# A change to a kernel

A Trainium2 kernel in raw Bass. Each change is traced through the code before it is run; then its result is given, and at the end why.

## The inputs

The reference program's inputs, by name, type and shape:

~~~text
x: float32 [8192, 128]
adj: float32 [8192, 8192]
L0_gnn_W: float32 [128, 128]
L0_gnn_B: float32 [128]
L0_ffn_gate_w: float32 [128, 16]
L0_ffn_gate_b: float32 [16]
L0_ffn_w1: float32 [16, 128, 256]
L0_ffn_b1: float32 [16, 256]
L0_ffn_w2: float32 [16, 256, 128]
L0_ffn_b2: float32 [16, 128]
L0_ffn_gamma: float32 [128]
L0_ffn_beta: float32 [128]
~~~

## The kernel

This version passes the check below.

~~~python
import concourse.bass as bass
from concourse import mybir
from contextlib import ExitStack
F32 = mybir.dt.float32
I32 = mybir.dt.int32
U32 = mybir.dt.uint32
ALU = mybir.AluOpType
ACT = mybir.ActivationFunctionType
AX = mybir.AxisListType
P = 128
EPS = 1e-5
TINY = 1e-18
RSQRT_BITS = 1597463007.0
RSQRT_STEPS = 3
def gnn_moe_kernel(nc, x, adj, gnn_w, gnn_b, gate_w, gate_b, w1, b1, w2, b2, gamma, beta, out):
    N, D = x.shape
    E, _, F = w1.shape
    FT = F // P
    K = 2
    TB = 4
    ROWS = TB * P
    GROUPS = N // ROWS
    JC = 1024
    CHUNKS = N // JC
    RING = 4
    PAIRS = JC // (2 * P)
    PPG = CHUNKS * PAIRS
    WSLOTS = 2
    HALF = TB // 2
    REGION = N + P
    TILES = K * N // P + E
    SPARE = E * REGION
    U = 4
    assert TILES % U == 0
    adj_v = adj.rearrange("(g b p) j -> p g b j", b=TB, p=P)
    out_v = out.rearrange("(g b p) d -> p g b d", b=TB, p=P)
    x_v = x.rearrange("(t p) d -> p t d", p=P)
    rows_in = nc.dram_tensor("rows_in", [SPARE + E * P, D], F32).ap()
    rows_out = nc.dram_tensor("rows_out", [TILES * P, D], F32).ap()
    results_v = rows_out.rearrange("(n u p) d -> p n u d", u=U, p=P)
    ctx = ExitStack()
    with ctx:
        def sb(name, shape, dt=F32):
            return ctx.enter_context(nc.sbuf_tensor(name, shape, dt))
        def sem(name):
            return ctx.enter_context(nc.semaphore(name))
        chunk = sb("chunk", [P, RING, TB, JC])
        wT = sb("wT", [P, WSLOTS, 2 * ROWS])
        msg = sb("msg", [P, N // P, D])
        xs = sb("xs", [P, N // P, D])
        w1s = sb("w1s", [P, E, F])
        w2s = sb("w2s", [P, FT, E, D])
        b1_bc = sb("b1_bc", [P, E, F])
        b2_bc = sb("b2_bc", [P, E, D])
        gws = sb("gws", [P, E])
        wgs = sb("wgs", [P, D])
        bg_bc = sb("bg_bc", [P, D])
        gb_bc = sb("gb_bc", [P, E])
        gamma_bc = sb("gamma_bc", [P, D])
        beta_bc = sb("beta_bc", [P, D])
        ident = sb("ident", [P, P])
        ones = sb("ones", [P, P])
        before = sb("before", [P, P])
        tiny = sb("tiny", [P, 1])
        minus2 = sb("minus2", [P, 1])
        zeros = sb("zeros", [P, D])
        pool_carrier = sb("pool_carrier", [1, 3])
        carrier = sb("carrier", [1, 2])
        iota_e = sb("iota_e", [P, E])
        region0 = sb("region0", [P, E])
        y = sb("y", [P, TB, D])
        yT = sb("yT", [P, ROWS])
        accT = yT
        stats = sb("stats", [P, TB, 6])
        mv = sb("mv", [P, N // P, 2])
        rstd = sb("rstd", [P, N // P])
        var = sb("var", [P, TB])
        nt = sb("nt", [P, TB])
        rs = sb("rs", [P, TB])
        logits = sb("logits", [P, TB, E])
        top8 = sb("top8", [P, TB, 8])
        idx8 = sb("idx8", [P, TB, 8], U32)
        idxf = sb("idxf", [P, TB, K])
        dv = sb("dv", [P, TB])
        ed = sb("ed", [P, TB])
        share = sb("share", [P, N // P, K])
        hot = sb("hot", [P, K, TB, E])
        both = sb("both", [P, TB, E])
        rank = sb("rank", [P, TB, E])
        picked = sb("picked", [P, K, TB, E])
        rowf = sb("rowf", [P, K, TB])
        row_now = sb("row_now", [P, K, TB], I32)
        row_all = sb("row_all", [P, GROUPS, K * TB])
        nexts = sb("nexts", [P, E])
        ends = sb("ends", [1, E], I32)
        count = sb("count", [P, E])
        tiles_of = sb("tiles_of", [P, E])
        tiles_to = [sb(f"tiles_to{i}", [P, E]) for i in range(2)]
        steps128 = sb("steps128", [P, N // P])
        tile_no = sb("tile_no", [1, TILES])
        mv_now = sb("mv_now", [P, TB, 2])
        w_tab = sb("w_tab", [1, TILES], I32)
        r_tab = sb("r_tab", [1, TILES], I32)
        ring = chunk[:, :, :, :].rearrange("p r b j -> p (r b j)")
        rin = ring[:, 0:U * D].rearrange("p (u d) -> p u d", u=U)
        rT = ring[:, 512:512 + U * P].rearrange("p (u d) -> p u d", u=U)
        hs = ring[:, 1024:1024 + U * F].rearrange("p (u f) -> p u f", u=U)
        hT = ring[:, 2048:2048 + U * F].rearrange("p (u f) -> p u f", u=U)
        ro = ring[:, 3072:3072 + U * D].rearrange("p (u d) -> p u d", u=U)
        back = [ring[:, 4096 + i * 1024:5120 + i * 1024].rearrange("p (k d) -> p k d", k=K * TB) for i in range(2)]
        zs = [ring[:, i:i + ROWS].rearrange("p (b d) -> p b d", b=TB) for i in (6144, 8192)]
        fin = [ring[:, 6656 + i * ROWS:6656 + (i + 1) * ROWS].rearrange("p (b d) -> p b d", b=TB) for i in range(2)]
        row_back = [ring[:, 7680 + i * K * TB:7680 + (i + 1) * K * TB].bitcast(I32) for i in range(2)]
        moved = ring[:, 13312:13312 + GROUPS * K * TB * (E - 1)].rearrange("p (r e) -> p r e", e=E - 1)
        move = ring[:, 15360:15360 + GROUPS * K * TB]
        many = ring[0:1, 8192:8192 + TILES * E].rearrange("p (t e) -> p t e", e=E)
        tile_e = ring[0:1, 11264:11264 + TILES]
        tile_s = ring[0:1, 11456:11456 + TILES]
        over = ring[:, 12288:12288 + E * (N // P)].rearrange("p (e k) -> p e k", e=E)
        tp = [ctx.enter_context(nc.psum_tensor(f"tp{i}", [P, 2 * ROWS], F32)) for i in range(2)]
        acc = ctx.enter_context(nc.psum_tensor("acc", [P, ROWS], F32))
        sp_ = [ctx.enter_context(nc.psum_tensor(f"spare{i}", [P, ROWS], F32)) for i in range(2)]
        misc = ctx.enter_context(nc.psum_tensor("misc", [P, ROWS], F32))
        bank_x = [tp[0][:, 0:ROWS], tp[1][:, 0:ROWS], acc[:, :], sp_[0][:, :]]
        bank_y = [tp[0][:, ROWS:2 * ROWS], tp[1][:, ROWS:2 * ROWS], misc[:, :], sp_[1][:, :]]
        loaded = [sem(f"chunk_loaded{i}") for i in range(RING)]
        weights_in = sem("weights_in")
        x_in = sem("x_in")
        masked = sem("masked")
        logged = sem("logged")
        inverted = sem("inverted")
        squared = sem("squared")
        turned = sem("turned")
        weighted = sem("weighted")
        added = sem("added")
        accT_out = sem("accT_out")
        blank = sem("blank")
        zeros_ok = sem("zeros_ok")
        const_ok = sem("const_ok")
        vec = sem("vector_step")
        ln_ready = sem("ln_ready")
        misc_full = sem("misc_full")
        misc_read = sem("misc_read")
        hot_ready = sem("hot_ready")
        diff_ready = sem("diff_ready")
        exp_ready = sem("exp_ready")
        rows_ready = sem("rows_ready")
        carried = sem("carried")
        scattered = sem("scattered")
        y_free = sem("y_free")
        table_ready = sem("table_ready")
        spare_zero = sem("spare_zero")
        padded = sem("padded")
        all_in = sem("all_in")
        rin_full = [sem(f"rin_full{u}") for u in range(U)]
        rin_turned = sem("rin_turned")
        rT_ready = sem("rT_ready")
        hid_full = sem("hid_full")
        hs_ready = sem("hs_ready")
        hid_turned = sem("hid_turned")
        hT_ready = sem("hT_ready")
        o_full = sem("o_full")
        ro_ready = sem("ro_ready")
        ro_out = sem("ro_out")
        ro_free = sem("ro_free")
        idx_ready = sem("idx_ready")
        back_in = [sem(f"back_in{i}") for i in range(2)]
        fin_ready = sem("fin_ready")
        fin_free = sem("fin_free")
        stored = [sem(f"stored{i}") for i in range(2)]
        block = ctx.enter_context(nc.Block())
        W_DMAS = 9
        POOL_CONSTS = 8
        CONSTS = POOL_CONSTS + 2
        MISC = 4
        SETUP_MISC = 2
        def row(t):
            return t.rearrange("(a d) -> a d", a=1).partition_broadcast(P)
        @block.sync
        def _(sp):
            sp.dma_start(xs[:, :, :], x_v).then_inc(x_in, 16)
            def load(g, c):
                sp.dma_start(chunk[:, c % RING, :, :],
                             adj_v[:, g, :, c * JC:(c + 1) * JC]).then_inc(loaded[c % RING], 16)
            sp.dma_start(wgs[:, :], gnn_w).then_inc(x_in, 16)
            sp.dma_start(bg_bc[:, :], row(gnn_b)).then_inc(x_in, 16)
            for c in range(RING):
                load(0, c)
            for dst, src in ((gws[:, :], gate_w),
                             (gb_bc[:, :], row(gate_b)),
                             (w1s[:, :, :], w1.rearrange("e h f -> h e f")),
                             (w2s[:, 0, :, :], w2[:, 0:P, :].rearrange("e f h -> f e h")),
                             (w2s[:, 1, :, :], w2[:, P:2 * P, :].rearrange("e f h -> f e h")),
                             (b1_bc[:, :, :].rearrange("p e f -> p (e f)"), row(b1.rearrange("e f -> (e f)"))),
                             (b2_bc[:, :, :].rearrange("p e d -> p (e d)"), row(b2.rearrange("e d -> (e d)"))),
                             (gamma_bc[:, :], row(gamma)),
                             (beta_bc[:, :], row(beta))):
                sp.dma_start(dst, src).then_inc(weights_in, 16)
            def group(g, last):
                for c in range(CHUNKS):
                    if last and c + RING >= CHUNKS:
                        break
                    sp.wait_ge(turned, (g * CHUNKS + c + 1) * PAIRS)
                    n = c + RING
                    load(g + n // CHUNKS, n % CHUNKS)
            with sp.Fori(0, GROUPS - 1) as g:
                group(g, False)
            group(GROUPS - 1, True)
            sp.wait_ge(table_ready, 1)
            sp.wait_ge(all_in, 1)
            with sp.Fori(0, TILES // U) as n:
                for u in range(U):
                    r = sp.value_load(r_tab[0:1, bass.ds(n * U + u, 1)], min_val=0, max_val=SPARE + (E - 1) * P)
                    sp.wait_ge(rin_turned, n * U + u + 1)
                    sp.dma_start(rin[:, u, :], rows_in[bass.ds(r, P), :]).then_inc(rin_full[u], 16)
            sp.sem_inc(fin_free, 2)
            with sp.Fori(0, GROUPS // 2) as n:
                for i in range(2):
                    sp.wait_ge(fin_ready, 2 * n + i + 1)
                    sp.dma_start(out_v[:, 2 * n + i, :, :], fin[i]).then_inc(stored[i], 16)
                for i in range(2):
                    sp.wait_ge(stored[i], (n + 1) * 16)
                    sp.sem_inc(fin_free, 1)
            for i in range(2):
                sp.wait_ge(stored[i], GROUPS // 2 * 16)
        @block.gpsimd
        def _(pool):
            pool.memset(ident[:, :], 0.0).then_inc(blank, 1)
            pool.memset(before[:, :], 1.0).then_inc(blank, 1)
            pool.memset(ones[:, :], 1.0).then_inc(const_ok, 1)
            pool.memset(tiny[:, :], TINY).then_inc(const_ok, 1)
            pool.memset(zeros[:, :], 0.0).then_inc(zeros_ok, 1)
            pool.memset(pool_carrier[:, :], 0.0).then_inc(zeros_ok, 1)
            pool.iota(iota_e[:, :], pattern=[[1, E]], base=0, channel_multiplier=0,
                      allow_small_or_imprecise_dtypes=True).then_inc(const_ok, 1)
            pool.iota(region0[:, :], pattern=[[REGION, E]], base=0, channel_multiplier=0,
                      allow_small_or_imprecise_dtypes=True).then_inc(const_ok, 1)
            pool.iota(steps128[:, :], pattern=[[P, N // P]], base=0, channel_multiplier=0,
                      allow_small_or_imprecise_dtypes=True).then_inc(const_ok, 1)
            pool.iota(tile_no[:, :], pattern=[[1, TILES]], base=0, channel_multiplier=0,
                      allow_small_or_imprecise_dtypes=True).then_inc(const_ok, 1)
            pool.wait_ge(blank, 2)
            pool.affine_select(out=ident[:, :], in_=ident[:, :], compare_op=ALU.not_equal, fill=1.0,
                               base=0, pattern=[[-1, P]], channel_multiplier=1).then_inc(const_ok, 1)
            pool.affine_select(out=before[:, :], in_=before[:, :], compare_op=ALU.is_gt, fill=0.0,
                               base=0, pattern=[[1, P]], channel_multiplier=-1).then_inc(const_ok, 1)
            pool.wait_ge(zeros_ok, 2)
            for e in range(E):
                pool.dma_start(rows_in[SPARE + e * P:SPARE + (e + 1) * P, :], zeros[:, :]).then_inc(spare_zero, 16)
            def carry():
                pool.tensor_tensor(pool_carrier[0:1, 0:1], pool_carrier[0:1, 1:2], pool_carrier[0:1, 2:3],
                                   ALU.mult).then_inc(carried, 1)
            pool.sem_inc(y_free, 1)
            pool.sem_inc(carried, 1)
            with pool.Fori(0, GROUPS) as g:
                pool.wait_ge(carried, g + 1)
                pool.wait_ge(rows_ready, g + 1)
                carry()
                for k in range(K):
                    for b in range(TB):
                        pool.indirect_dma_start(
                            rows_in, bass.IndirectOffsetOnAxis(row_now[:, k, b:b + 1].bitcast(U32), 0),
                            y[:, b, :], None).then_inc(scattered, 16)
                pool.wait_ge(scattered, (g + 1) * K * TB * 16)
                pool.sem_inc(y_free, 1)
            pool.wait_ge(table_ready, 1)
            with pool.Fori(0, E) as e:
                end = pool.value_load(ends[0:1, bass.ds(e, 1)], min_val=0, max_val=SPARE - P)
                pool.dma_start(rows_in[bass.ds(end, P), :], zeros[:, :]).then_inc(padded, 16)
            pool.wait_ge(padded, E * 16)
            pool.wait_ge(spare_zero, E * 16)
            pool.sem_inc(all_in, 1)
            pool.sem_inc(ro_free, 1)
            with pool.Fori(0, TILES // U) as n:
                pool.wait_ge(ro_ready, (n + 1) * U)
                pool.dma_start(results_v[:, bass.ds(n, 1), :, :].rearrange("p a u d -> p (a u) d"),
                               ro).then_inc(ro_out, 16)
                pool.wait_ge(ro_out, (n + 1) * 16)
                pool.sem_inc(ro_free, 1)
            with pool.Fori(0, GROUPS // 2) as n:
                for i in range(2):
                    pool.wait_ge(carried, GROUPS + 2 * n + i + 1)
                    pool.wait_ge(idx_ready, 2 * n + i + 1)
                    carry()
                    for kb in range(K * TB):
                        pool.indirect_dma_start(
                            back[i][:, kb, :], None, rows_out,
                            bass.IndirectOffsetOnAxis(row_back[i][:, kb:kb + 1].bitcast(U32), 0)).then_inc(back_in[i], 16)
        @block.scalar
        def _(act):
            act.preload_act_table_set("natural_log_exp_and_others")
            act.sem_inc(weighted, 2)
            act.wait_ge(const_ok, CONSTS)
            def half(c, hb):
                return chunk[:, c % RING, hb * HALF:(hb + 1) * HALF, :]
            def log_half(g, c, hb):
                act.wait_ge(masked, (g * CHUNKS + c) * 2 + hb + 1)
                act.activation(half(c, hb), half(c, hb), ACT.Ln, bias=tiny[:, 0:1]).then_inc(logged, 1)
            def invert_half(g, c, hb):
                act.wait_ge(logged, (g * CHUNKS + c) * 2 + hb + 1)
                act.activation(half(c, hb), half(c, hb), ACT.Exp, scale=-1.0).then_inc(inverted, 1)
            def weigh(g, m):
                act.wait_ge(turned, g * PPG + m + 1)
                act.wait_ge(added, g * PPG + m + 1)
                act.activation(wT[:, m % WSLOTS, :], tp[m % 2][:, :], ACT.Exp, bias=minus2[:, 0:1],
                               scale=-2.0).then_inc(weighted, 1)
            def soften(g):
                act.wait_ge(diff_ready, g + 1)
                act.activation(ed[:, :], dv[:, :], ACT.Exp).then_inc(exp_ready, 1)
            def group(g, gate, last):
                for m in range(PPG):
                    c, k = divmod(m, PAIRS)
                    weigh(g, m)
                    n = c + 2
                    if not (last and n >= CHUNKS):
                        (log_half if k < 2 else invert_half)(g + n // CHUNKS, n % CHUNKS, k % 2)
                    if gate and m == 9:
                        soften(g - 1)
            for c in range(2):
                for hb in range(2):
                    log_half(0, c, hb)
                for hb in range(2):
                    invert_half(0, c, hb)
            group(0, False, False)
            with act.Fori(1, GROUPS - 1) as g:
                group(g, True, False)
            group(GROUPS - 1, True, True)
            soften(GROUPS - 1)
            with act.Fori(0, TILES // U) as n:
                for u in range(U):
                    act.wait_ge(rin_turned, U + n * U + u + 1)
                    act.activation(rT[:, u, :], bank_x[u][:, 0:P], ACT.Copy).then_inc(rT_ready, 1)
                for u in range(U):
                    act.wait_ge(hid_turned, n * U + u + 1)
                    act.activation(hT[:, u, :], bank_x[u][:, P:P + F], ACT.Relu).then_inc(hT_ready, 1)
        @block.vector
        def _(dve):
            steps = [0]
            def plain_next():
                dve.tensor_copy(carrier[0:1, 1:2], carrier[0:1, 0:1])
            def link(ins, base, plain=False):
                steps[0] += 1
                ins.then_inc(vec, 1)
                dve.wait_ge(vec, base + steps[0])
                if plain:
                    plain_next()
            def half(c, hb):
                return chunk[:, c % RING, hb * HALF:(hb + 1) * HALF, :]
            def mask_half(g, c, hb):
                if hb == 0:
                    dve.wait_ge(loaded[c % RING], (g * (CHUNKS // RING) + c // RING + 1) * 16)
                dve.scalar_tensor_tensor(out=half(c, hb), in0=half(c, hb), scalar=1.0, in1=half(c, hb),
                                         op0=ALU.is_lt, op1=ALU.mult).then_inc(masked, 1)
            def square_half(g, c, hb):
                dve.wait_ge(inverted, (g * CHUNKS + c) * 2 + hb + 1)
                dve.scalar_tensor_tensor(out=half(c, hb), in0=half(c, hb), scalar=2.0, in1=half(c, hb),
                                         op0=ALU.subtract, op1=ALU.mult).then_inc(squared, 1)
            def rows_norm(src, dst, base, last_inc=None):
                plain_next()
                for b in range(TB):
                    ins = dve.bn_stats(stats[:, b, :], src[:, b, :])
                link(ins, base, plain=True)
                for b in range(TB):
                    ins = dve.bn_aggr(mv_now[:, b, :], stats[:, b, :])
                link(ins, base)
                link(dve.tensor_scalar(var[:, :], mv_now[:, :, 1], EPS, None, ALU.add), base)
                link(dve.tensor_scalar(rs[:, :].bitcast(I32), var[:, :].bitcast(I32), -0.5, RSQRT_BITS,
                                       ALU.mult, ALU.add), base)
                for _ in range(RSQRT_STEPS):
                    link(dve.tensor_tensor(nt[:, :], rs[:, :], rs[:, :], ALU.mult), base)
                    link(dve.tensor_tensor(nt[:, :], nt[:, :], var[:, :], ALU.mult), base)
                    link(dve.tensor_scalar(nt[:, :], nt[:, :], -0.5, 1.5, ALU.mult, ALU.add), base)
                    link(dve.tensor_tensor(rs[:, :], rs[:, :], nt[:, :], ALU.mult), base)
                ins = normalise(src, dst, mv_now, rs)
                if last_inc is None:
                    link(ins, base)
                else:
                    ins.then_inc(last_inc, 1)
            def normalise(src, dst, mvs, rss):
                for b in range(TB):
                    ins = dve.tensor_scalar(dst[:, b, :], src[:, b, :], mvs[:, b, 0:1], rss[:, b:b + 1],
                                            ALU.subtract, ALU.mult)
                return ins
            def blocks(t, g):
                return t[:, bass.ds(g * TB, TB), :] if len(t.shape) == 3 else t[:, bass.ds(g * TB, TB)]
            dve.memset(minus2[:, :], -2.0).then_inc(const_ok, 1)
            dve.memset(carrier[:, :], 0.0).then_inc(const_ok, 1)
            dve.wait_ge(const_ok, CONSTS)
            for hb in range(2):
                mask_half(0, 0, hb)
            dve.sem_inc(misc_read, 1)
            dve.wait_ge(x_in, 3 * 16)
            NORM_STEPS = 4 + 4 * RSQRT_STEPS
            with dve.Fori(0, GROUPS) as g:
                base = g * NORM_STEPS
                steps[0] = 0
                rows_norm(blocks(xs, g), y, base, ln_ready)
                dve.wait_ge(misc_full, g * SETUP_MISC + 1)
                dve.tensor_copy(yT[:, :], misc[:, :]).then_inc(misc_read, 1)
                dve.wait_ge(misc_full, g * SETUP_MISC + 2)
                dve.tensor_tensor(blocks(msg, g), misc[:, :].rearrange("p (b d) -> p b d", b=TB),
                                  bg_bc[:, :].unsqueeze(1).to_broadcast([P, TB, D]), ALU.add).then_inc(misc_read, 1)
            for c in range(1, 3):
                for hb in range(2):
                    mask_half(0, c, hb)
            for hb in range(2):
                square_half(0, 0, hb)
            dve.wait_ge(weights_in, W_DMAS * 16)
            SETUP_ALL = GROUPS * NORM_STEPS
            GATE_STEPS = 10
            dve.tensor_copy(nexts[:, :], region0[:, :]).then_inc(vec, 1)
            dve.wait_ge(vec, SETUP_ALL + 1)
            def spread(t, shape):
                return t.to_broadcast(shape)
            def gate_sum(g):
                dve.wait_ge(added, (g + 1) * PPG + WSLOTS)
                dve.tensor_copy(accT[:, :], acc[:, :]).then_inc(accT_out, 1)
            def gate_base(g):
                return SETUP_ALL + 1 + g * (NORM_STEPS + GATE_STEPS)
            def gate_rows(g):
                base = gate_base(g)
                steps[0] = 0
                dve.wait_ge(misc_full, SETUP_MISC * GROUPS + g * MISC + 1)
                dve.tensor_tensor(blocks(xs, g), misc[:, :].rearrange("p (b d) -> p b d", b=TB),
                                  blocks(xs, g), ALU.add).then_inc(misc_read, 1)
                dve.wait_ge(misc_read, 1 + SETUP_MISC * GROUPS + g * MISC + 1)
                dve.wait_ge(y_free, g + 1)
                rows_norm(blocks(xs, g), y, base, ln_ready)
                dve.tensor_copy(blocks(mv, g), mv_now[:, :, :])
                dve.tensor_copy(blocks(rstd, g), rs[:, :])
            def gate_turn(g):
                dve.wait_ge(misc_full, SETUP_MISC * GROUPS + g * MISC + 2)
                dve.tensor_copy(yT[:, :], misc[:, :]).then_inc(misc_read, 1)
            def gate_choose(g):
                base = gate_base(g)
                results = SETUP_MISC * GROUPS + g * MISC
                dve.wait_ge(misc_full, results + 3)
                dve.tensor_tensor(logits[:, :, :], misc[:, 0:TB * E].rearrange("p (b e) -> p b e", b=TB),
                                  gb_bc[:, :].unsqueeze(1).to_broadcast([P, TB, E]), ALU.add).then_inc(misc_read, 1)
                dve.wait_ge(misc_read, 1 + results + 3)
                plain_next()
                for b in range(TB):
                    ins = dve.max(top8[:, b, :], logits[:, b, :])
                link(ins, base, plain=True)
                for b in range(TB):
                    ins = dve.max_index(idx8[:, b, :], top8[:, b, :], logits[:, b, :])
                link(ins, base)
                dve.tensor_tensor(dv[:, :], top8[:, :, 1], top8[:, :, 0], ALU.subtract).then_inc(diff_ready, 1)
                link(dve.tensor_copy(idxf[:, :, :], idx8[:, :, 0:K]), base)
                for k in range(K):
                    ins = dve.tensor_tensor(hot[:, k, :, :], iota_e[:, :].unsqueeze(1).to_broadcast([P, TB, E]),
                                            idxf[:, :, k:k + 1].to_broadcast([P, TB, E]), ALU.is_equal)
                link(ins, base)
                dve.tensor_tensor(both[:, :, :], hot[:, 0, :, :], hot[:, 1, :, :], ALU.add).then_inc(hot_ready, 1)
            def gate_place(g):
                base = gate_base(g)
                dve.wait_ge(misc_full, SETUP_MISC * GROUPS + g * MISC + 4)
                dve.tensor_tensor(rank[:, :, :], misc[:, 0:TB * E].rearrange("p (b e) -> p b e", b=TB),
                                  nexts[:, :].unsqueeze(1).to_broadcast([P, TB, E]), ALU.add).then_inc(vec, 1)
                steps[0] += 1
                dve.wait_ge(vec, base + steps[0])
                dve.tensor_tensor(nexts[:, :], misc[:, TB * E:(TB + 1) * E], nexts[:, :], ALU.add).then_inc(misc_read, 1)
                link(dve.tensor_tensor(picked[:, :, :, :], hot[:, :, :, :],
                                       rank[:, :, :].unsqueeze(1).to_broadcast([P, K, TB, E]), ALU.mult), base)
                link(dve.reduce_sum(rowf[:, :, :], picked[:, :, :, :], AX.X), base)
                dve.tensor_copy(row_all[:, bass.ds(g, 1), :].rearrange("p a k -> p (a k)"),
                                rowf[:, :, :].rearrange("p k b -> p (k b)"))
                dve.tensor_copy(row_now[:, :, :], rowf[:, :, :]).then_inc(rows_ready, 1)
                dve.wait_ge(exp_ready, g + 1)
                link(dve.tensor_scalar(dv[:, :], ed[:, :], 1.0, None, ALU.add), base)
                link(dve.reciprocal(dv[:, :], dv[:, :]), base)
                mine = blocks(share, g)
                dve.tensor_copy(mine[:, :, 0], dv[:, :])
                link(dve.tensor_tensor(mine[:, :, 1], ed[:, :], dv[:, :], ALU.mult), base)
            def group(g, gate, last):
                if gate:
                    gate_sum(g - 1)
                for m in range(PPG):
                    c, k = divmod(m, PAIRS)
                    n = c + (1 if k < 2 else 3)
                    if not (last and n >= CHUNKS):
                        (square_half if k < 2 else mask_half)(g + n // CHUNKS, n % CHUNKS, k % 2)
                    if gate and m == 2:
                        gate_rows(g - 1)
                    if gate and m == 5:
                        gate_turn(g - 1)
                    if gate and m == 7:
                        gate_choose(g - 1)
                    if gate and m == 11:
                        gate_place(g - 1)
                        assert steps[0] == NORM_STEPS + GATE_STEPS
            group(0, False, False)
            with dve.Fori(1, GROUPS - 1) as g:
                group(g, True, False)
            group(GROUPS - 1, True, True)
            g = GROUPS - 1
            gate_sum(g)
            gate_rows(g)
            gate_turn(g)
            gate_choose(g)
            gate_place(g)
            base = gate_base(GROUPS)
            steps[0] = 0
            link(dve.tensor_copy(ends[:, :], nexts[0:1, :]), base)
            link(dve.tensor_tensor(count[:, :], nexts[:, :], region0[:, :], ALU.subtract), base)
            NB = N // P
            link(dve.tensor_tensor(over, count[:, :].unsqueeze(2).to_broadcast([P, E, NB]),
                                   steps128[:, :].unsqueeze(1).to_broadcast([P, E, NB]), ALU.is_gt), base)
            link(dve.reduce_sum(tiles_of[:, :], over, AX.X), base)
            upto, step = tiles_of, 1
            while step < E:
                to = tiles_to[0] if upto is not tiles_to[0] else tiles_to[1]
                dve.tensor_copy(to[:, 0:step], upto[:, 0:step])
                link(dve.tensor_tensor(to[:, step:E], upto[:, step:E], upto[:, 0:E - step], ALU.add), base)
                upto, step = to, 2 * step
            link(dve.tensor_tensor(many, upto[0:1, :].unsqueeze(1).to_broadcast([1, TILES, E]),
                                   tile_no[:, :].unsqueeze(2).to_broadcast([1, TILES, E]), ALU.is_le), base)
            link(dve.reduce_sum(tile_e, many, AX.X), base)
            link(dve.tensor_tensor(many, many, tiles_of[0:1, :].unsqueeze(1).to_broadcast([1, TILES, E]), ALU.mult), base)
            link(dve.reduce_sum(tile_s, many, AX.X), base)
            link(dve.tensor_tensor(tile_s, tile_no[:, :], tile_s, ALU.subtract), base)
            link(dve.tensor_scalar(w_tab[:, :], tile_e, float(E - 1), None, ALU.min), base)
            link(dve.tensor_scalar(tile_e, tile_e, float(REGION), None, ALU.mult), base)
            dve.scalar_tensor_tensor(out=r_tab[:, :], in0=tile_s, scalar=float(P), in1=tile_e,
                                     op0=ALU.mult, op1=ALU.add).then_inc(table_ready, 1)
            dve.wait_ge(table_ready, 1)
            link(dve.tensor_scalar(tiles_of[:, :], tiles_of[:, :], float(P), -float(REGION), ALU.mult, ALU.add), base)
            rows_flat = row_all[:, :, :].rearrange("p g k -> p (g k)")
            wide = [P, GROUPS * K * TB, E - 1]
            link(dve.tensor_tensor(moved, rows_flat.unsqueeze(2).to_broadcast(wide),
                                   region0[:, 1:E].unsqueeze(1).to_broadcast(wide), ALU.is_ge), base)
            link(dve.tensor_tensor(moved, moved, tiles_of[:, 0:E - 1].unsqueeze(1).to_broadcast(wide), ALU.mult), base)
            link(dve.reduce_sum(move, moved, AX.X), base)
            link(dve.tensor_tensor(rows_flat, rows_flat, move, ALU.add), base)
            with dve.Fori(0, TILES // U) as n:
                for u in range(U):
                    e = dve.value_load(w_tab[0:1, bass.ds(n * U + u, 1)], min_val=0, max_val=E - 1)
                    dve.wait_ge(hid_full, n * U + u + 1)
                    dve.tensor_tensor(hs[:, u, :], bank_y[u][:, P:P + F],
                                      b1_bc[:, bass.ds(e, 1), :].rearrange("p a f -> p (a f)"), ALU.add).then_inc(hs_ready, 1)
                for u in range(U):
                    e = dve.value_load(w_tab[0:1, bass.ds(n * U + u, 1)], min_val=0, max_val=E - 1)
                    dve.wait_ge(o_full, n * U + u + 1)
                    if u == 0:
                        dve.wait_ge(ro_free, n + 1)
                    dve.tensor_tensor(ro[:, u, :], bank_y[u][:, 0:D],
                                      b2_bc[:, bass.ds(e, 1), :].rearrange("p a d -> p (a d)"), ALU.add).then_inc(ro_ready, 1)
            dve.wait_ge(ro_free, TILES // U + 1)
            for i in range(2):
                dve.tensor_copy(row_back[i], row_all[:, i, :]).then_inc(idx_ready, 1)
            LIST_STEPS = steps[0]
            LAST_STEPS = NORM_STEPS + 6
            def last_stage(g, i, n, more):
                lbase = base + LIST_STEPS + g * LAST_STEPS
                steps[0] = 0
                z = zs[i]
                link(normalise(blocks(xs, g), z, blocks(mv, g), blocks(rstd, g)), lbase)
                dve.wait_ge(back_in[i], (n + 1) * K * TB * 16)
                mine = blocks(share, g)
                for k in range(K):
                    for b in range(TB):
                        ins = dve.scalar_tensor_tensor(out=z[:, b, :], in0=back[i][:, k * TB + b, :],
                                                       scalar=mine[:, b, k:k + 1], in1=z[:, b, :],
                                                       op0=ALU.mult, op1=ALU.add)
                    link(ins, lbase)
                if more:
                    dve.tensor_copy(row_back[i], row_all[:, bass.ds(g + 2, 1), :].rearrange("p a k -> p (a k)")).then_inc(idx_ready, 1)
                rows_norm(z, z, lbase)
                link(dve.tensor_tensor(z, z, gamma_bc[:, :].unsqueeze(1).to_broadcast([P, TB, D]), ALU.mult), lbase)
                link(dve.tensor_tensor(z, z, beta_bc[:, :].unsqueeze(1).to_broadcast([P, TB, D]), ALU.add), lbase)
                assert steps[0] == LAST_STEPS
                dve.wait_ge(fin_free, g + 1)
                dve.tensor_tensor(fin[i], z, blocks(xs, g), ALU.add).then_inc(fin_ready, 1)
            with dve.Fori(0, GROUPS // 2 - 1) as n:
                for i in range(2):
                    last_stage(2 * n + i, i, n, True)
            for i in range(2):
                last_stage(GROUPS - 2 + i, i, GROUPS // 2 - 1, False)
        @block.tensor
        def _(pe):
            pe.sem_inc(added, WSLOTS)
            pe.wait_ge(const_ok, CONSTS)
            pe.wait_ge(x_in, 3 * 16)
            def turn_rows():
                for b in range(TB):
                    ins = pe.transpose(misc[:, b * P:(b + 1) * P], y[:, b, :], ident[:, :])
                ins.then_inc(misc_full, 1)
            with pe.Fori(0, GROUPS) as g:
                pe.wait_ge(ln_ready, g + 1)
                turn_rows()
                pe.wait_ge(misc_read, 1 + g * SETUP_MISC + 1)
                for b in range(TB):
                    ins = pe.matmul(misc[:, b * D:(b + 1) * D], yT[:, b * P:(b + 1) * P], wgs[:, :],
                                    start=True, stop=True)
                ins.then_inc(misc_full, 1)
                pe.wait_ge(misc_read, 1 + g * SETUP_MISC + 2)
            def gate_sum(g):
                pe.wait_ge(misc_read, 1 + SETUP_MISC * GROUPS + g * MISC)
                for b in range(TB):
                    ins = pe.transpose(misc[:, b * P:(b + 1) * P], accT[:, b * P:(b + 1) * P], ident[:, :])
                ins.then_inc(misc_full, 1)
            def gate_turn(g):
                pe.wait_ge(ln_ready, GROUPS + g + 1)
                turn_rows()
            def gate_logits(g):
                pe.wait_ge(misc_read, 1 + SETUP_MISC * GROUPS + g * MISC + 2)
                for b in range(TB):
                    ins = pe.matmul(misc[:, b * E:(b + 1) * E], yT[:, b * P:(b + 1) * P], gws[:, :],
                                    start=True, stop=True)
                ins.then_inc(misc_full, 1)
            def gate_ranks(g):
                pe.wait_ge(hot_ready, g + 1)
                flat = both[:, :, :].rearrange("p b e -> p (b e)")
                pe.matmul(misc[:, 0:TB * E], before[:, :], flat, start=True, stop=False, skip_group_check=True)
                for d in range(1, TB):
                    pe.matmul(misc[:, d * E:TB * E], ones[:, :], flat[:, 0:(TB - d) * E], start=False,
                              stop=(d == TB - 1), skip_group_check=True)
                for b in range(TB):
                    ins = pe.matmul(misc[:, TB * E:(TB + 1) * E], ones[:, :], flat[:, b * E:(b + 1) * E],
                                    start=(b == 0), stop=(b == TB - 1), skip_group_check=True)
                ins.then_inc(misc_full, 1)
            def group(g, gate, last):
                def products(m):
                    pe.wait_ge(weighted, g * PPG + m + 1 + 2)
                    if gate and m == 0:
                        pe.wait_ge(accT_out, g)
                    for k in range(2):
                        n = 2 * m + k
                        ins = pe.matmul(acc[:, :], msg[:, n, :], wT[:, m % WSLOTS, k * ROWS:(k + 1) * ROWS],
                                        start=(n == 0), stop=(n == 2 * PPG - 1))
                    ins.then_inc(added, 1)
                for m in range(PPG):
                    c, k = divmod(m, PAIRS)
                    if k == 0:
                        pe.wait_ge(squared, (g * CHUNKS + c + 1) * 2)
                    pe.wait_ge(weighted, g * PPG + m + 1)
                    for t in range(2):
                        for b in range(TB):
                            j = (2 * k + t) * P
                            ins = pe.transpose(tp[m % 2][:, t * ROWS + b * P:t * ROWS + (b + 1) * P],
                                               chunk[:, c % RING, b, j:j + P], ident[:, :])
                    ins.then_inc(turned, 1)
                    if m:
                        products(m - 1)
                    if gate and m == 1:
                        gate_sum(g - 1)
                    if gate and m == 4:
                        gate_turn(g - 1)
                    if gate and m == 6:
                        gate_logits(g - 1)
                    if gate and m == 10:
                        gate_ranks(g - 1)
                products(PPG - 1)
            pe.wait_ge(weights_in, W_DMAS * 16)
            group(0, False, False)
            with pe.Fori(1, GROUPS - 1) as g:
                group(g, True, False)
            g = GROUPS - 1
            group(g, True, True)
            pe.wait_ge(accT_out, GROUPS)
            gate_sum(g)
            gate_turn(g)
            gate_logits(g)
            gate_ranks(g)
            pe.sem_inc(rin_turned, U)
            pe.wait_ge(misc_read, 1 + SETUP_MISC * GROUPS + GROUPS * MISC)
            pe.wait_ge(table_ready, 1)
            with pe.Fori(0, TILES // U) as n:
                for u in range(U):
                    pe.wait_ge(rin_full[u], (n + 1) * 16)
                    pe.transpose(bank_x[u][:, 0:P], rin[:, u, :], ident[:, :]).then_inc(rin_turned, 1)
                for u in range(U):
                    e = pe.value_load(w_tab[0:1, bass.ds(n * U + u, 1)], min_val=0, max_val=E - 1)
                    pe.wait_ge(rT_ready, n * U + u + 1)
                    pe.matmul(bank_y[u][:, P:P + F], rT[:, u, :],
                              w1s[:, bass.ds(e, 1), :].rearrange("p a f -> p (a f)"),
                              start=True, stop=True).then_inc(hid_full, 1)
                for u in range(U):
                    pe.wait_ge(hs_ready, n * U + u + 1)
                    for t in range(FT):
                        ins = pe.transpose(bank_x[u][:, P + t * P:P + (t + 1) * P], hs[:, u, t * P:(t + 1) * P],
                                           ident[:, :])
                    ins.then_inc(hid_turned, 1)
                for u in range(U):
                    e = pe.value_load(w_tab[0:1, bass.ds(n * U + u, 1)], min_val=0, max_val=E - 1)
                    pe.wait_ge(hT_ready, n * U + u + 1)
                    for t in range(FT):
                        ins = pe.matmul(bank_y[u][:, 0:D], hT[:, u, t * P:(t + 1) * P],
                                        w2s[:, t, bass.ds(e, 1), :].rearrange("p a d -> p (a d)"),
                                        start=(t == 0), stop=(t == FT - 1))
                    ins.then_inc(o_full, 1)
                pe.wait_ge(ro_ready, (n + 1) * U)
_INS = ['x', 'adj', 'L0_gnn_W', 'L0_gnn_B', 'L0_ffn_gate_w', 'L0_ffn_gate_b', 'L0_ffn_w1', 'L0_ffn_b1',
        'L0_ffn_w2', 'L0_ffn_b2', 'L0_ffn_gamma', 'L0_ffn_beta']
_OUTS = [((8192, 128), 'float32')]
def kernel(**inputs):
    import numpy as _np
    import concourse.bacc as _bacc
    from concourse import mybir as _mybir
    from concourse.bass_utils import run_bass_kernel_spmd as _run
    nc = _bacc.Bacc("TRN2", target_bir_lowering=False, num_devices=1)
    arrays, args = {}, []
    for name in _INS:
        a = _np.ascontiguousarray(inputs[name])
        arrays[f"in_{name}_dram"] = a
        args.append(nc.dram_tensor(f"in_{name}_dram", a.shape, _mybir.dt.from_np(a.dtype), kind="ExternalInput").ap())
    for i, (shape, dtype) in enumerate(_OUTS):
        dt = _mybir.dt.from_np(_np.dtype(dtype))
        args.append(nc.dram_tensor(f"out_{i}_dram", shape, dt, kind="ExternalOutput").ap())
    gnn_moe_kernel(nc, *args)
    r = _run(nc, [arrays], core_ids=[0])
    got = tuple(r.results[0][f"out_{i}_dram"] for i in range(len(_OUTS)))
    return got[0]
~~~

## The check

Each version is built for the chip and then run in the instruction-level simulator with its race detector on. The run must end, and the outputs must be finite and agree with the reference within bounds. A version can fail by a data race, a semaphore race, a deadlock, NaN or inf, wrong values, a read of memory that it has not written, or a refusal by the build. The simulator fills memory that was never written with NaN and refuses most reads of bytes that still belong to an earlier tile. The race detector takes semaphore waits and drains, with what follows from them, as order. Queue order serves between TensorE's matmuls and transposes, except in the row-tile case below; on another engine it does not order a compute instruction's write after an earlier compute instruction's read, whatever the distance. It also counts as data races, when nothing orders them, two engines on one PSUM bank and 32-partition quadrant, reads included; two matmuls from different row tiles of one tiling mode into one bank and quadrant; and two Pool instructions in which different Q7 cores both read or both write the same 16 partitions, the cores being counted from each operand's start partition. A wait on an engine's compute instruction covers its earlier compute instructions. Most reads of SBUF or PSUM bytes last written under another tensor's name are refused, padding included.

## Change 1, to the kernel above

~~~diff
--- before.py
+++ after.py
@@ -35,9 +35,11 @@
     adj_v = adj.rearrange("(g b p) j -> p g b j", b=TB, p=P)
     out_v = out.rearrange("(g b p) d -> p g b d", b=TB, p=P)
     x_v = x.rearrange("(t p) d -> p t d", p=P)
+    H = U // 2
+    TURNS = TILES // U
     rows_in = nc.dram_tensor("rows_in", [SPARE + E * P, D], F32).ap()
     rows_out = nc.dram_tensor("rows_out", [TILES * P, D], F32).ap()
-    results_v = rows_out.rearrange("(n u p) d -> p n u d", u=U, p=P)
+    results_v = rows_out.rearrange("(n u p) d -> p n u d", u=H, p=P)
     ctx = ExitStack()
     with ctx:
         def sb(name, shape, dt=F32):
@@ -161,7 +163,7 @@
         hT_ready = sem("hT_ready")
         o_full = sem("o_full")
         ro_ready = sem("ro_ready")
-        ro_out = sem("ro_out")
+        ro_out = [sem(f"ro_out{h}") for h in range(2)]
         ro_free = sem("ro_free")
         idx_ready = sem("idx_ready")
         back_in = [sem(f"back_in{i}") for i in range(2)]
@@ -270,13 +272,14 @@
             pool.wait_ge(padded, E * 16)
             pool.wait_ge(spare_zero, E * 16)
             pool.sem_inc(all_in, 1)
-            pool.sem_inc(ro_free, 1)
-            with pool.Fori(0, TILES // U) as n:
-                pool.wait_ge(ro_ready, (n + 1) * U)
-                pool.dma_start(results_v[:, bass.ds(n, 1), :, :].rearrange("p a u d -> p (a u) d"),
-                               ro).then_inc(ro_out, 16)
-                pool.wait_ge(ro_out, (n + 1) * 16)
-                pool.sem_inc(ro_free, 1)
+            pool.sem_inc(ro_free, 2)
+            with pool.Fori(0, TURNS) as n:
+                for h in range(2):
+                    pool.wait_ge(ro_ready, n * U + (h + 1) * H)
+                    pool.dma_start(results_v[:, bass.ds(2 * n + h, 1), :, :].rearrange("p a u d -> p (a u) d"),
+                                   ro[:, h * H:(h + 1) * H, :]).then_inc(ro_out[h], 16)
+                    pool.wait_ge(ro_out[h], (n + 1) * 16)
+                    pool.sem_inc(ro_free, 1)
             with pool.Fori(0, GROUPS // 2) as n:
                 for i in range(2):
                     pool.wait_ge(carried, GROUPS + 2 * n + i + 1)
@@ -326,13 +329,26 @@
                 group(g, True, False)
             group(GROUPS - 1, True, True)
             soften(GROUPS - 1)
-            with act.Fori(0, TILES // U) as n:
-                for u in range(U):
-                    act.wait_ge(rin_turned, U + n * U + u + 1)
+            def copy_rows(n, h):
+                for i in range(H):
+                    u = (h % 2) * H + i
+                    act.wait_ge(rin_turned, U + n * U + h * H + i + 1)
                     act.activation(rT[:, u, :], bank_x[u][:, 0:P], ACT.Copy).then_inc(rT_ready, 1)
-                for u in range(U):
-                    act.wait_ge(hid_turned, n * U + u + 1)
+            def relu_hidden(n, h):
+                for i in range(H):
+                    u = (h % 2) * H + i
+                    act.wait_ge(hid_turned, n * U + h * H + i + 1)
                     act.activation(hT[:, u, :], bank_x[u][:, P:P + F], ACT.Relu).then_inc(hT_ready, 1)
+            def step(n, last):
+                copy_rows(n, 1)
+                relu_hidden(n, 0)
+                if not last:
+                    copy_rows(n, 2)
+                relu_hidden(n, 1)
+            copy_rows(0, 0)
+            with act.Fori(0, TURNS - 1) as n:
+                step(n, False)
+            step(TURNS - 1, True)
         @block.vector
         def _(dve):
             steps = [0]
@@ -391,15 +407,21 @@
             dve.sem_inc(misc_read, 1)
             dve.wait_ge(x_in, 3 * 16)
             NORM_STEPS = 4 + 4 * RSQRT_STEPS
-            with dve.Fori(0, GROUPS) as g:
-                base = g * NORM_STEPS
+            def norm_group(g):
                 steps[0] = 0
-                rows_norm(blocks(xs, g), y, base, ln_ready)
+                rows_norm(blocks(xs, g), y, g * NORM_STEPS, ln_ready)
+            def keep_group(g, more):
                 dve.wait_ge(misc_full, g * SETUP_MISC + 1)
                 dve.tensor_copy(yT[:, :], misc[:, :]).then_inc(misc_read, 1)
+                if more:
+                    norm_group(g + 1)
                 dve.wait_ge(misc_full, g * SETUP_MISC + 2)
                 dve.tensor_tensor(blocks(msg, g), misc[:, :].rearrange("p (b d) -> p b d", b=TB),
                                   bg_bc[:, :].unsqueeze(1).to_broadcast([P, TB, D]), ALU.add).then_inc(misc_read, 1)
+            norm_group(0)
+            with dve.Fori(0, GROUPS - 1) as g:
+                keep_group(g, True)
+            keep_group(GROUPS - 1, False)
             for c in range(1, 3):
                 for hb in range(2):
                     mask_half(0, c, hb)
@@ -532,20 +554,35 @@
             link(dve.tensor_tensor(moved, moved, tiles_of[:, 0:E - 1].unsqueeze(1).to_broadcast(wide), ALU.mult), base)
             link(dve.reduce_sum(move, moved, AX.X), base)
             link(dve.tensor_tensor(rows_flat, rows_flat, move, ALU.add), base)
-            with dve.Fori(0, TILES // U) as n:
-                for u in range(U):
-                    e = dve.value_load(w_tab[0:1, bass.ds(n * U + u, 1)], min_val=0, max_val=E - 1)
-                    dve.wait_ge(hid_full, n * U + u + 1)
+            def expert_of(n, h, i):
+                return dve.value_load(w_tab[0:1, bass.ds(n * U + h * H + i, 1)], min_val=0, max_val=E - 1)
+            def bias_hidden(n, h):
+                for i in range(H):
+                    u = (h % 2) * H + i
+                    e = expert_of(n, h, i)
+                    dve.wait_ge(hid_full, n * U + h * H + i + 1)
                     dve.tensor_tensor(hs[:, u, :], bank_y[u][:, P:P + F],
                                       b1_bc[:, bass.ds(e, 1), :].rearrange("p a f -> p (a f)"), ALU.add).then_inc(hs_ready, 1)
-                for u in range(U):
-                    e = dve.value_load(w_tab[0:1, bass.ds(n * U + u, 1)], min_val=0, max_val=E - 1)
-                    dve.wait_ge(o_full, n * U + u + 1)
-                    if u == 0:
-                        dve.wait_ge(ro_free, n + 1)
+            def bias_output(n, h):
+                for i in range(H):
+                    u = (h % 2) * H + i
+                    e = expert_of(n, h, i)
+                    dve.wait_ge(o_full, n * U + h * H + i + 1)
+                    if i == 0:
+                        dve.wait_ge(ro_free, 2 * n + h + 1)
                     dve.tensor_tensor(ro[:, u, :], bank_y[u][:, 0:D],
                                       b2_bc[:, bass.ds(e, 1), :].rearrange("p a d -> p (a d)"), ALU.add).then_inc(ro_ready, 1)
-            dve.wait_ge(ro_free, TILES // U + 1)
+            def step(n, first):
+                bias_hidden(n, 0)
+                if not first:
+                    bias_output(n, -1)
+                bias_hidden(n, 1)
+                bias_output(n, 0)
+            step(0, True)
+            with dve.Fori(1, TURNS) as n:
+                step(n, False)
+            bias_output(TURNS, -1)
+            dve.wait_ge(ro_free, 2 * TURNS + 2)
             for i in range(2):
                 dve.tensor_copy(row_back[i], row_all[:, i, :]).then_inc(idx_ready, 1)
             LIST_STEPS = steps[0]
@@ -665,31 +702,60 @@
             pe.sem_inc(rin_turned, U)
             pe.wait_ge(misc_read, 1 + SETUP_MISC * GROUPS + GROUPS * MISC)
             pe.wait_ge(table_ready, 1)
-            with pe.Fori(0, TILES // U) as n:
-                for u in range(U):
-                    pe.wait_ge(rin_full[u], (n + 1) * 16)
+            def expert_of(n, h, i):
+                return pe.value_load(w_tab[0:1, bass.ds(n * U + h * H + i, 1)], min_val=0, max_val=E - 1)
+            def turn_tile(n, h, first=False):
+                for i in range(H):
+                    u = (h % 2) * H + i
+                    if not first:
+                        pe.wait_ge(hT_ready, n * U + h * H + i + 1 - U)
+                    pe.wait_ge(rin_full[u], (n + 1 + h // 2) * 16)
                     pe.transpose(bank_x[u][:, 0:P], rin[:, u, :], ident[:, :]).then_inc(rin_turned, 1)
-                for u in range(U):
-                    e = pe.value_load(w_tab[0:1, bass.ds(n * U + u, 1)], min_val=0, max_val=E - 1)
-                    pe.wait_ge(rT_ready, n * U + u + 1)
+            def hidden(n, h, first=False):
+                for i in range(H):
+                    u = (h % 2) * H + i
+                    e = expert_of(n, h, i)
+                    if not first:
+                        pe.wait_ge(ro_ready, n * U + h * H + i + 1 - U)
+                    pe.wait_ge(rT_ready, n * U + h * H + i + 1)
                     pe.matmul(bank_y[u][:, P:P + F], rT[:, u, :],
                               w1s[:, bass.ds(e, 1), :].rearrange("p a f -> p (a f)"),
                               start=True, stop=True).then_inc(hid_full, 1)
-                for u in range(U):
-                    pe.wait_ge(hs_ready, n * U + u + 1)
+            def turn_hidden(n, h):
+                for i in range(H):
+                    u = (h % 2) * H + i
+                    pe.wait_ge(hs_ready, n * U + h * H + i + 1)
                     for t in range(FT):
                         ins = pe.transpose(bank_x[u][:, P + t * P:P + (t + 1) * P], hs[:, u, t * P:(t + 1) * P],
                                            ident[:, :])
                     ins.then_inc(hid_turned, 1)
-                for u in range(U):
-                    e = pe.value_load(w_tab[0:1, bass.ds(n * U + u, 1)], min_val=0, max_val=E - 1)
-                    pe.wait_ge(hT_ready, n * U + u + 1)
+            def output(n, h):
+                for i in range(H):
+                    u = (h % 2) * H + i
+                    e = expert_of(n, h, i)
+                    pe.wait_ge(hT_ready, n * U + h * H + i + 1)
                     for t in range(FT):
                         ins = pe.matmul(bank_y[u][:, 0:D], hT[:, u, t * P:(t + 1) * P],
                                         w2s[:, t, bass.ds(e, 1), :].rearrange("p a d -> p (a d)"),
                                         start=(t == 0), stop=(t == FT - 1))
                     ins.then_inc(o_full, 1)
-                pe.wait_ge(ro_ready, (n + 1) * U)
+            def step(n, kind):
+                hidden(n, 0, kind == "first")
+                if kind != "first":
+                    output(n, -1)
+                turn_tile(n, 1, kind == "first")
+                turn_hidden(n, 0)
+                hidden(n, 1, kind == "first")
+                output(n, 0)
+                if kind != "last":
+                    turn_tile(n, 2)
+                turn_hidden(n, 1)
+            turn_tile(0, 0, True)
+            step(0, "first")
+            with pe.Fori(1, TURNS - 1) as n:
+                step(n, "middle")
+            step(TURNS - 1, "last")
+            output(TURNS, -1)
 _INS = ['x', 'adj', 'L0_gnn_W', 'L0_gnn_B', 'L0_ffn_gate_w', 'L0_ffn_gate_b', 'L0_ffn_w1', 'L0_ffn_b1',
         'L0_ffn_w2', 'L0_ffn_b2', 'L0_ffn_gamma', 'L0_ffn_beta']
 _OUTS = [((8192, 128), 'float32')]
~~~

### Trace

1. The hunks, in order.
   - Shapes: `H = 2`, `TURNS = TILES // 4`. `results_v` is now cut with `u=H`.
   - Semaphores: `ro_out` becomes two.
   - Pool: `ro_free` starts at 2. Each turn stores `ro` in two halves.
   - Scalar: `copy_rows`/`relu_hidden` work in halves, with `rT`, `hT`, `bank_x`, `rin_turned` and `hid_turned`.
   - Vector setup: the norm of group g+1 moves between the `yT` copy and the `msg` add.
   - Vector experts: `bias_hidden`/`bias_output` in halves, with `hs`, `ro`, `bank_y`. The final wait is `2 * TURNS + 2`.
   - Tensor experts: `turn_tile`, `hidden`, `turn_hidden`, `output` in halves, pipelined. The turn-end wait on `ro_ready` is gone.

2. Names and shapes. `U` and `TILES` are defined above `H` and `TURNS`. N is 8192, so `TILES` is 128 + E. With E = 8, for example, `TILES` = 136 and `TURNS` = 34. `results_v` then has n = 68, and `bass.ds(2 * n + h, 1)` reaches 67. Its `p (a u) d` form is [128, 2, 128], like `ro[:, h*H:(h+1)*H, :]`. On the vector engine `step` is first an integer and later a function. The `while step < E` loop ends before the `def`, and no closure above it reads the name.

3. Setup: can norm g+1 overwrite `y` while TensorE still reads it? `keep_group` first waits `misc_full >= 2g + 1`, which `turn_rows` of g sets on its last transpose. The earlier transposes are covered, and the matmul phase reads `yT`, not `y`. `yT` is next written after `misc_full >= 2(g+1) + 1`, which follows the matmuls of g on TensorE.

4. Can `mv_now`, `rs` or `stats` be overwritten under the previous `normalise`, since vector queue order does not serve a write after a read? Norm g ends with an increment of `ln_ready`. TensorE waits `ln_ready >= g + 1`, then sets `misc_full` 2g+1, and the vector engine waits for that before norm g+1. The chain is closed. In the first gate, norm comes after later `misc_full` waits, so that one closes too.

5. Step counts. `rows_norm` with `last_inc` links 4 + 12 = 16 = `NORM_STEPS`. Norm 0 uses base 0 and norm g+1 uses base (g+1)·16. Groups 0 to GROUPS-1 each run once, so `SETUP_ALL` holds. `misc_read` still gains the copy first and the add second. TensorE waits `1 + 2g + 1` before writing `misc` with matmuls and `1 + 2g + 2` before the next transposes. The `msg` write is covered by that last wait. TensorE for g+1 waits `ln_ready >= g + 2`, which the vector engine sets before the `msg` add, and that add needs only g's matmuls. There is no cycle.

6. Tile numbering. In every helper the tile is T = 4n + 2h + i and the slot is u = (h % 2)·2 + i. For h = -1, u is 2 or 3 and T = 4n-2, 4n-1. For h = 2, u is 0 or 1 and T = 4n+4, 4n+5. The slot is always T mod 4. `rin_full[u] >= (n + 1 + h // 2) * 16` gives n+1 loads for h = 0, 1 and n+2 for h = 2, which is the load count of T.

7. Order of increments. TensorE runs `turn_tile(0,0)`, then step 0: hidden 0,1; turn 2,3; turn_hidden 0,1; hidden 2,3; output 0,1; turn 4,5; turn_hidden 2,3. Step 1: hidden 4,5; output 2,3; turn 6,7; turn_hidden 4,5; hidden 6,7; output 4,5; turn 8,9; turn_hidden 6,7. Each kind goes up in tile order, so each counter names its tile. Scalar: copy 0,1; copy 2,3; relu 0,1; copy 4,5; relu 2,3. Vector: hidden 0,1; 2,3; output 0,1; then hidden 4,5; output 2,3; hidden 6,7; output 4,5.

8. Does the first trip stall? Hidden 0,1 need `rT_ready` 1,2, set by `copy_rows(0,0)`. Turn 2,3 needs only loads. Turn_hidden 0,1 needs `hs_ready` 1,2. Hidden 2,3 needs `rT_ready` 3,4, from a copy that waits `rin_turned` 7,8, already given. Output 0,1 needs `hT_ready` 1,2, whose relu waits `hid_turned` 1,2. Turn 4,5 needs `hT_ready` 1,2 and a second load, which SP issues at `rin_turned >= 5`, 6. Turn_hidden 2,3 needs `hs_ready` 3,4, which precedes `bias_output(0,0)` on the vector engine. No wait looks ahead.

9. Middle trip, n = 1. Hidden 4,5 wait `ro_ready` 1,2, set by `bias_output(0,0)` with `ro_free >= 1`. Output 2,3 waits `hT_ready` 3,4. Turn 6,7 waits the same. Hidden 6,7 wait `ro_ready` 3,4; `bias_output(1,-1)` has `o_full` 3,4 and `ro_free >= 2`, held from the start. `bias_output(1,0)` waits `ro_free >= 3`, given after Pool's store of half 0, which needed only `ro_ready >= 2`. Later trips repeat this with 4 added to the tile numbers and their counts, and 2 to `ro_free`.

10. Last trip. TensorE's `"last"` skips turn_tile(n,2), scalar's `last` skips `copy_rows(n,2)`, and both end on `TURNS - 1`. `output(TURNS, -1)` and `bias_output(TURNS, -1)` handle the final two tiles, with indices TILES-2 and TILES-1. Pool's last half waits `ro_ready >= TILES`. `ro_free` totals 2 + 2·TURNS, exactly the final wait.

11. PSUM: do two engines meet on one bank? `bank_x` and `bank_y` are eight separate banks. Transpose of T into `bank_x[u]` waits `hT_ready >= T + 1 - 4`, so the relu and the earlier copy of T-4 are done. Turn_hidden of T waits `hs_ready`, which follows `hid_full`, which follows `rT_ready`: copy of T is done. Hidden of T in `bank_y[u]` waits `ro_ready` for T-4. Output of T waits `hT_ready`, which follows the vector read of the hidden result.

12. First uses, where `first` drops the waits. `bank_x[0]` and `bank_x[1]` are `tp`, whose last scalar reads TensorE awaited through `weighted` in the final `products`. `bank_y[0]` is likewise covered. `acc` was read by the vector engine before `accT_out`, and `misc` before the full `misc_read` wait; both precede the loop. The spare banks have no earlier use.

13. Accumulation. The Trainium skill's PSUM page says a starting matmul clears the written-bits of its whole bank. The two `output` matmuls of one tile are adjacent in the loop on `t`, with nothing else into that bank between them, so the partial sum survives.

14. SBUF reuse. `rT` slot for T is written after `rin_turned` for T, and turn T follows hidden T-4 on TensorE (turn 4,5 after hidden 0,1; turn 6,7 after hidden 2,3). `hs` for T follows `hid_full` T, behind turn_hidden T-4. `hT` for T follows `hid_turned` T: turn_hidden 4,5 is behind output 0,1, and turn_hidden 6,7 behind output 2,3. Since matmuls complete in program order, these increments cover the reads. `rin` slots wait for `rin_turned >= T + 1`, meaning transpose T-4.

15. `ro`. Half k = 2n+h needs the store of half k-2: `ro_free` is then 2 + (k-1) = k + 1 = `2 * n + h + 1`. For h = -1 the value is 2n, also k + 1. The wait at `i == 0` covers both slots. Each `ro_out[h]` has one DMA in flight, awaited to its full 16 as the DMA page asks, so `rows_out` has landed before Pool's gathers.

16. Is a negative constant in `n * U + h * H + i` a trap? The loops using h = -1 start at n = 1, so the smallest index is 2 and the smallest waits are positive. Register expressions with `g - 1` already appear in the gate calls. `value_load` totals per turn stay at 8 on each engine.

17. Weighing. No fault was met. The riskiest access is the early transpose of tiles 4n+4, 4n+5 into `bank_x[0]` and `bank_x[1]` inside the same turn. It is closed by `pe.wait_ge(hT_ready, n * U + h * H + i + 1 - U)`. A small residue remains in the builder's handling of the added negative term. The forecast is that the version passes.

Verdict before the run: it passes the check (chance of passing: 93 in 100).

### Result

The version passed the check.

## Why change 1 passed

A near version failed with a data race:

~~~text
PsumBankConflict: PSUM bank conflict (core 0): PE WRITE(tp0) and the earlier Activation READ(tp0) both use PSUM bank 0, partitions 0-31, and nothing orders them: the earlier instruction is Activation instruction #1045 and engine PE is only synchronized with Activation instructions through #1044.
Prior Instruction I-1172 : ACT Activation wait:S[hid_turned]>=R[Activation_tmp_1169] out=[dt.float32@chunk_set+2048:[[16384, 128], [1, 256]]] in=[dt.float32@tp0_set+128:[[1024, 128], [1, 256]], 0, 1, 0] func=ActivationFunctionType.Relu  update:S[hT_ready]++1
[cut]
~~~

From that version to this one:

~~~diff
--- before.py
+++ after.py
@@ -705,13 +705,17 @@
             def expert_of(n, h, i):
                 return pe.value_load(w_tab[0:1, bass.ds(n * U + h * H + i, 1)], min_val=0, max_val=E - 1)
-            def turn_tile(n, h):
+            def turn_tile(n, h, first=False):
                 for i in range(H):
                     u = (h % 2) * H + i
+                    if not first:
+                        pe.wait_ge(hT_ready, n * U + h * H + i + 1 - U)
                     pe.wait_ge(rin_full[u], (n + 1 + h // 2) * 16)
                     pe.transpose(bank_x[u][:, 0:P], rin[:, u, :], ident[:, :]).then_inc(rin_turned, 1)
-            def hidden(n, h):
+            def hidden(n, h, first=False):
                 for i in range(H):
                     u = (h % 2) * H + i
                     e = expert_of(n, h, i)
+                    if not first:
+                        pe.wait_ge(ro_ready, n * U + h * H + i + 1 - U)
                     pe.wait_ge(rT_ready, n * U + h * H + i + 1)
                     pe.matmul(bank_y[u][:, P:P + F], rT[:, u, :],
@@ -726,7 +730,5 @@
                                            ident[:, :])
                     ins.then_inc(hid_turned, 1)
-            def output(n, h, first=False):
-                if not first:
-                    pe.wait_ge(ro_ready, n * U + h * H + H - U)
+            def output(n, h):
                 for i in range(H):
                     u = (h % 2) * H + i
@@ -739,18 +741,17 @@
                     ins.then_inc(o_full, 1)
             def step(n, kind):
-                hidden(n, 0)
-                turn_tile(n, 1)
+                hidden(n, 0, kind == "first")
                 if kind != "first":
-                    output(n, -1, kind == "second")
+                    output(n, -1)
+                turn_tile(n, 1, kind == "first")
                 turn_hidden(n, 0)
-                hidden(n, 1)
+                hidden(n, 1, kind == "first")
+                output(n, 0)
                 if kind != "last":
                     turn_tile(n, 2)
-                output(n, 0, kind == "first")
                 turn_hidden(n, 1)
-            turn_tile(0, 0)
+            turn_tile(0, 0, True)
             step(0, "first")
-            step(1, "second")
-            with pe.Fori(2, TURNS - 1) as n:
+            with pe.Fori(1, TURNS - 1) as n:
                 step(n, "middle")
             step(TURNS - 1, "last")
~~~

The place most easily broken is `bank_x[0]`. `turn_tile(n, 2)` transposes tile 4n+4 into `tp0` in the same turn in which the scalar engine reads tile 4n from that bank with its Relu.

Two things order the pair. `turn_tile` waits `hT_ready >= n * U + h * H + i + 1 - U`, which is 4n+1 and 4n+2 for h = 2. `output(n, 0)`, now issued first, waits for the same values.

The near version had neither before the transpose: `turn_tile(n, 2)` stood ahead of `output(n, 0, ...)` and had no `hT_ready` wait. Its message names a PE write to `tp0`, the Relu reading `tp0_set+128` and bank 0. The last scalar wait before it was `rT_ready` in `hidden(0, 1)`. Scalar order is copies of tiles 0 to 3, then the Relu of tile 0. That fits "only synchronized ... through #1044" with the Relu as #1045. The PE instruction is not named, so `turn_tile(0, 2)` is likely.

The `bank_y` twin is kept by the new `ro_ready` wait in `hidden`: `bias_output(n - 1, 0)` comes after the `hs_ready` increments that TensorE has awaited. Dropping only that wait is not run.

That two engines on one bank and quadrant must be ordered comes from the check and the PSUM page.

The trace in hindsight. The forecast was right. Step 11 decided it, with step 17 naming the exact access that the near version lost.

Step 16 is false in "`value_load` totals per turn stay at 8 on each engine". The vector and tensor engines make 6 in the first turn, 8 in the later ones and 2 in the tail; SP makes 4 per turn.

Step 17 credits one line. The wait inside `output(n, 0)`, issued earlier with the same values 4n+1 and 4n+2, also closes that access.

The pass settles step 17's doubt about the builder and the negative term, as well as the slot and bank counts of steps 6 to 15 in the simulator. It settles nothing on a chip.

To carry over. When a loop over PSUM slots is software-pipelined so that the next tile is written before the old turn ends, check for each bank that the writer has waited for the previous tile's last reader on the other engine, not merely for an earlier instruction of that engine.
